# A change to a kernel

A Trainium2 kernel in raw Bass. Each change is traced through the code before it is run; then its result is given, and at the end why.

## The inputs

From the reference program:

~~~python
kernel_name = 'mk_dlrm_tower_d1_rec_r8_0c36bf'
~~~

The reference program's inputs, by name, type and shape:

~~~text
dense_ctx: float32 [2048, 16]
ids: int32 [2048, 16]
tbl_0: float32 [12500, 16]
tbl_1: float32 [1250, 16]
tbl_2: float32 [1000, 16]
tbl_3: float32 [1250, 16]
tbl_4: float32 [12500, 16]
tbl_5: float32 [125000, 16]
tbl_6: float32 [125000, 16]
tbl_7: float32 [125000, 16]
tbl_8: float32 [1250, 16]
tbl_9: float32 [1000, 16]
tbl_10: float32 [12500, 16]
tbl_11: float32 [1000, 16]
tbl_12: float32 [1250, 16]
tbl_13: float32 [12500, 16]
tbl_14: float32 [1250, 16]
tbl_15: float32 [1250, 16]
r_x0: float32 [2048, 39, 16]
W_top1: float32 [272, 512]
b_top1: float32 [512]
W_top2: float32 [512, 256]
b_top2: float32 [256]
W_top3: float32 [256, 1]
L0_rec_w: float32 [16, 16, 16]
L0_rec_alpha: float32 [624, 16]
L0_rec_hv: float32 [16, 16, 1]
~~~

## The kernel

This version passes the check below.

~~~python
from contextlib import ExitStack
import numpy as np
import concourse.bass as bass
from concourse import mybir
F32 = mybir.dt.float32
F32R = mybir.dt.float32r
F16 = mybir.dt.float16
BF16 = mybir.dt.bfloat16
I32 = mybir.dt.int32
ALU = mybir.AluOpType
ACT = mybir.ActivationFunctionType
AX_X = mybir.AxisListType.X
P = 128
VOCAB = [12500, 1250, 1000, 1250, 12500, 125000, 125000, 125000, 1250, 1000, 12500, 1000, 1250, 12500, 1250, 1250]
B, F, H, D, K = 2048, 39, 16, 16, 16
S = len(VOCAB)
E = S * D
REP = F
BLOCK = S * D
J = 8
ONE_HOT = [2, 9, 11, 1, 3, 8, 12, 14, 15]
GATHERED = [s for s in range(S) if s not in ONE_HOT]
RC = 125
ROWS = 2 * RC
DIGITS = [VOCAB[s] // ROWS for s in ONE_HOT]
DMAX = max(DIGITS)
NSMALL = len(ONE_HOT)
COLS = [2 * q * D for q in DIGITS]
COL0 = [sum(COLS[:n]) for n in range(NSMALL)]
W = sum(COLS)
PARTS = 3
TILES = B // P
HALF, QUARTER = B // 2, B // 4
GB = 256
TPG = GB // P
GROUPS = B // GB
QT = TILES // 4
HP = H // 2
F8 = -(-F // 8)
FM = 32
MC = J // 2
NC = MC + 1
EXW = MC * P + P
XLP = (NC + 1) // 2
N1, N2 = 512, 256
DC = 16
def first_value(f):
    return BLOCK * f // REP
def reads_late(f):
    return any(first_value(f) < (s + 1) * D and first_value(f) + J > s * D for s in ONE_HOT[-LATE:])
def spread_runs(chosen):
    runs = []
    for lo, hi in ((0, FM), (FM, F)):
        for odd in (0, 1):
            fs = [f for f in range(lo + odd, hi, 2) if chosen(f)]
            while fs:
                n = 1
                while n < len(fs) and fs[n] == fs[0] + 2 * n and first_value(fs[n]) == first_value(fs[0]) + 13 * n:
                    n += 1
                n -= n > 1 and first_value(fs[n - 1]) + J > E
                width = min(J, E - first_value(fs[0]))
                runs.append((fs[0], n, first_value(fs[0]), width))
                fs = fs[n:]
    return runs
LATE = 2
RUNS = spread_runs(lambda f: True)
assert not any(reads_late(f) for f in range(FM))
EARLY_RUNS, LATE_RUNS = spread_runs(lambda f: not reads_late(f)), spread_runs(reads_late)
FIRST_COLS = COL0[3]
LAST_COEF_AT = {4: 4, 6: 4, 8: 8}
HOTS_BEHIND_RELU = {2: (5,)}
HOTS_BEHIND_SPREAD = {1: (2,), 2: (6, 7)}
HOTS_BEHIND_Z = {1: (3, 4), 2: (8,)}
PREFETCH = 2
PIECES = 4
UNIT_STEPS = (1, 1, 2, 3, 3, 4, 5, 5, 6) + tuple(range(8, 26))
LAYER1_AT, LAYER2_AT = (0, 1), (2, 3)
ACT_HOTS = ((2, 4, 5, 7), tuple(range(2, NSMALL)))
def vector_hots(half, n):
    return sum(2 - (m in ACT_HOTS[h]) for h in range(half + 1) for m in range(NSMALL if h < half else n + 1))
def scalar_hots(half, n):
    return sum(m in ACT_HOTS[h] for h in range(half + 1) for m in range(NSMALL if h < half else n + 1))
def units_at(step):
    return [NSMALL + i for i, at in enumerate(UNIT_STEPS) if at == step]
def gathered_by(g):
    return 16 * TPG * len(GATHERED) * (g // 2 + 1)
def shape_constants():
    e = np.arange(F * BLOCK).reshape(F, D, D)
    first = np.array([first_value(f) for f in range(F)])[:, None, None, None]
    slot = (e[:, :, None, :] // REP) == first + np.arange(J)[None, None, :, None]
    slot_mask = np.zeros((F8 * 8, D, P), np.float32)
    slot_mask[0:F] = slot.reshape(F, D, P)
    slot_mask = slot_mask.reshape(F8, P, P).transpose(1, 0, 2).reshape(P, F8 * P)
    slot_block = (np.arange(P)[:, None] // D == np.arange(J)[None]).astype(np.float32)
    rows = np.arange(P)
    half = np.stack([rows // FM % 2 == 0, rows // FM % 2 == 1, rows // 64 == 0, rows // 64 == 1], 1)
    low_digit = np.arange(P)[:, None] + RC * np.arange(2)
    high_digit = np.broadcast_to(np.arange(DMAX), (P, DMAX))
    one = np.ones((P, 1))
    return slot_mask, np.concatenate([slot_block, half, low_digit, high_digit, one], 1).astype(np.float32)
def dlrm_tower(nc, ids, ids_d, small_tables, tables, x0_m, x0_l, dense_t, alpha, w_hv, w1z, w1d, w2, b2, w3,
               slot_mask, masks, y):
    with ExitStack() as ctx:
        def sb(name, shape, dt=F32):
            return ctx.enter_context(nc.sbuf_tensor(name, shape, dt))
        def sem(name):
            return ctx.enter_context(nc.semaphore(name))
        ident = sb("ident", [P, P])
        warm = sb("warm", [P, 2])
        ids_sb = sb("ids_sb", [P, TILES, S], I32)
        e_all = sb("e_all", [P, TILES * E])
        spread = sb("spread", [P, 2, TPG, EXW])
        x0_main = sb("x0_main", [P, 2, HP, GB])
        x0_last = sb("x0_last", [P, 2, HP, GB])
        prod = sb("prod", [P, NC, HP, GB])
        coef = sb("coef", [P, NC, HP, 2 * K])
        z_sb = sb("z_sb", [P, 2, 2, GB])
        h1_sb = sb("h1_sb", [P, N1 // P, GB])
        h2_sb = sb("h2_sb", [P, N2 // P, GB])
        y_sb = sb("y_sb", [P, GROUPS, GB // 4])
        dense_sb = sb("dense_sb", [P, B], F32R)
        w1z_sb = sb("w1z_sb", [P, 2, N1])
        w1d_sb = sb("w1d_sb", [P, N1], F32R)
        w2_sb = sb("w2_sb", [P, N1 // P, N2])
        b2_sb = sb("b2_sb", [P, N2 // P])
        w3_sb = sb("w3_sb", [P, N2 // P])
        masks_sb = sb("masks_sb", [P, J + 7 + DMAX])
        block_sb, half_sb = masks_sb[:, 0:J], masks_sb[:, J:J + 4]
        low_sb, high_sb = masks_sb[0:RC, J + 4:J + 6], masks_sb[:, J + 6:J + 6 + DMAX]
        one_sb = masks_sb[0:RC, J + 6 + DMAX:J + 7 + DMAX]
        parts = sb("parts", [RC, PARTS, W], BF16)
        onehot = sb("onehot", [RC, NSMALL, 2, HALF], BF16)
        low16 = sb("low16", [P, NSMALL * TILES], F16)
        low_h = sb("low_h", [P, NSMALL, HALF], F16)
        pick = sb("pick", [P, NSMALL * TILES, DMAX])
        picked = sb("picked", [P, 2, QT * DMAX * D])
        low_dram = nc.dram_tensor("low_dram", [2, NSMALL, HALF], F16, kind="Internal").ap()
        alpha_sb = sb("alpha_sb", [P, F8, K])
        w_hv_sb = sb("w_hv_sb", [P, K * H + K])
        wh_sb = sb("wh_sb", [P, K, H])
        bsum_sb = sb("bsum_sb", [P, F + 1, K])
        arena = prod[:, :, :, :].rearrange("p c h b -> p (c h b)")
        at = [0]
        def early(n):
            at[0] += n
            assert at[0] <= 3 * HP * GB
            return arena[:, at[0] - n:at[0]]
        wblock = prod[:, 3, :, :].rearrange("p h (j b) -> p (h j) b", b=H)
        wblock = wblock.rearrange("p (k j) h -> p k j h", k=K)
        blast = prod[:, 4, :, :].rearrange("p h (f j) -> p (h f) j", j=J)
        blast = blast.rearrange("p (k h f) j -> p k h f j", k=K, h=2)
        mask_sb = early(F8 * P)
        alpha_block = early(F8 * 8 * K).rearrange("p (c f k) -> p c f k", c=F8, f=8)
        table_sb = early(W)
        rest_sb = early(W)[0:RC, :]
        ids_i = early(2 * NSMALL * TILES).bitcast(I32).rearrange("p (a c) -> p a c", a=2)
        ids_f = early(2 * NSMALL * TILES).rearrange("p (a c) -> p a c", a=2)
        high = early(4 * NSMALL * TILES).rearrange("p (i a c) -> p i a c", i=2, a=2)
        dense_stage = x0_last[:, 1, :, :].rearrange("p h b -> p (h b)")
        dense_f = [dense_stage[:, a * HALF:(a + 1) * HALF] for a in range(2)]
        w1d_f = z_sb[:, 0, :, :].rearrange("p a b -> p (a b)")
        bank = [ctx.enter_context(nc.psum_tensor(f"bank{i}", [P, 512], F32)) for i in range(8)]
        z_ps = bank[0:2]
        t_ps = bank[2:4]
        h1_ps = bank[4:6]
        look_ps = bank[6:8]
        def value_bank(g, i):
            return t_ps[(XLP * g + i) % 2]
        h2_ps, y_ps = h1_ps[0], h1_ps[1]
        b_ps, c_ps, c4_ps = bank[0:2], bank[4], bank[5]
        prep_in = sem("prep_in")
        masks_in = sem("masks_in")
        coef_in = sem("coef_in")
        table_in = sem("table_in")
        mlp_in = sem("mlp_in")
        pads_done = sem("pads_done")
        dense_in = sem("dense_in")
        dense_high = sem("dense_high")
        dense_low = sem("dense_low")
        warm_ready = sem("warm_ready")
        ident_done = sem("ident_done")
        ids_in = sem("ids_in")
        digits_in = sem("digits_in")
        digit_step = sem("digit_step")
        low_ready = sem("low_ready")
        low_stored = sem("low_stored")
        low_in = [sem(f"low_in{i}") for i in range(NSMALL // 3)]
        pick_ready = sem("pick_ready")
        wh_done = sem("wh_done")
        alpha_spread = sem("alpha_spread")
        bsum_done = sem("bsum_done")
        bsum_copied = sem("bsum_copied")
        wblock_done = sem("wblock_done")
        blast_done = sem("blast_done")
        c_done = sem("c_done")
        coef_done = sem("coef_done")
        split_step = sem("split_step")
        onehot_ready = sem("onehot_ready")
        distance_done = sem("distance_done")
        act_onehot = sem("act_onehot")
        onehot_used = sem("onehot_used")
        picked_out = sem("picked_out")
        looked_up = sem("looked_up")
        gathered = [sem(f"gathered{i}") for i in range(2)]
        main_in = [sem(f"main_in{i}") for i in range(2)]
        last_in = [sem(f"last_in{i}") for i in range(2)]
        spread_ready = sem("spread_ready")
        late_spread = sem("late_spread")
        transposed = sem("transposed")
        product_ready = sem("product_ready")
        contracted = sem("contracted")
        z_ready = sem("z_ready")
        h1_summed = sem("h1_summed")
        h1_ready = sem("h1_ready")
        h2_summed = sem("h2_summed")
        h2_ready = sem("h2_ready")
        y_summed = sem("y_summed")
        y_ready = sem("y_ready")
        stored = sem("stored")
        PREP_LOADS, MLP_LOADS, DENSE_LOADS = 2, 4, 2
        block = ctx.enter_context(nc.Block())
        @block.sync
        def _(sp):
            sp.dma_start(ids_i, ids_d).then_inc(digits_in, 16)
            sp.dma_start(masks_sb[:, :], masks).then_inc(masks_in, 16)
            sp.dma_start(w_hv_sb[:, :], w_hv.unsqueeze(0).broadcast_to([J, D, K * H + K])).then_inc(coef_in, 16)
            sp.dma_start(alpha_sb[:, :, :], alpha.rearrange("(c p) k -> p c k", p=P)).then_inc(prep_in, 16)
            sp.dma_start(mask_sb, slot_mask).then_inc(prep_in, 16)
            sp.dma_start(table_sb, small_tables).then_inc(table_in, 16)
            def load_low(a, tables):
                if a > 0:
                    sp.wait_ge(onehot_ready, vector_hots(0, NSMALL - 1))
                    if ACT_HOTS[0]:
                        sp.wait_ge(act_onehot, scalar_hots(0, NSMALL - 1))
                for n in tables:
                    sp.dma_start(low_h[:, n:n + 3, :].rearrange("p n b -> p (n b)"),
                                 low_dram[a, n:n + 3, :].rearrange("n b -> (n b)").unsqueeze(0).broadcast_to(
                                     [P, 3 * HALF])).then_inc(low_in[n // 3], 16)
            sp.wait_ge(low_stored, 16)
            load_low(0, (0, 3, 6))
            def load_main(g, p):
                for j in range(2):
                    sp.dma_start(x0_main[64 * j:64 * j + 2 * FM, p, :, :].rearrange("r (q h) b -> r q (h b)", q=PIECES),
                                 x0_m[g].rearrange("q r c -> r q c")).then_inc(main_in[p], 16)
            def load_last(g, p):
                out = x0_last[:, p, :, :].rearrange("r (q h) b -> r q (h b)", q=PIECES)
                for q in range(PIECES):
                    sp.dma_start(out[:, q, :], x0_l[g, q].unsqueeze(1).broadcast_to(
                        [2 * 8, J, HP * GB // PIECES])).then_inc(last_in[p], 16)
            sp.dma_start(dense_stage, dense_t).then_inc(dense_in, 16)
            sp.dma_start(w1d_f, w1d).then_inc(dense_in, 16)
            load_main(0, 0)
            load_last(0, 0)
            load_main(1, 1)
            sp.wait_ge(gathered[1], gathered_by(1))
            sp.dma_start(w1z_sb[:, :, :], w1z.rearrange("(a p) n -> p a n", p=P)).then_inc(mlp_in, 16)
            sp.dma_start(w2_sb[:, :, :], w2.rearrange("(a p) n -> p a n", p=P)).then_inc(mlp_in, 16)
            sp.dma_start(w3_sb[:, :], w3).then_inc(mlp_in, 16)
            sp.wait_ge(dense_low, 4)
            load_last(1, 1)
            for g in range(2, GROUPS):
                sp.wait_ge(product_ready, NC * (g - 2) + MC)
                if g == 2:
                    load_low(1, (0,))
                if g == 3:
                    load_low(1, (3, 6))
                load_main(g, g % 2)
                sp.wait_ge(product_ready, NC * (g - 1))
                if g == 2:
                    sp.wait_ge(gathered[0], gathered_by(2))
                load_last(g, g % 2)
            sp.wait_ge(y_ready, GROUPS)
            sp.dma_start(y.rearrange("(g q b) a -> q g (b a)", g=GROUPS, q=4), y_sb[0:97:32, :, :]).then_inc(stored, 16)
            sp.wait_ge(stored, 16)
        @block.gpsimd
        def _(pool):
            pool.dma_start(ids_sb[:, :, :], ids).then_inc(ids_in, 16)
            pool.memset(ident[:, :], 0.0).then_inc(ident_done, 1)
            pool.wait_ge(ident_done, 1)
            pool.affine_select(out=ident[:, :], in_=ident[:, :], compare_op=ALU.not_equal, fill=1.0, base=0,
                               pattern=[[-1, P]], channel_multiplier=1).then_inc(ident_done, 1)
            pool.wait_ge(ids_in, 16)
            for g in range(GROUPS):
                if g >= 2:
                    pool.wait_ge(gathered[g % 2], gathered_by(g - 2))
                for t in range(g * TPG, (g + 1) * TPG):
                    for s in GATHERED:
                        pool.indirect_dma_start(
                            out=e_all[:, t * E + s * D:t * E + (s + 1) * D], out_offset=None,
                            in_=tables[s], in_offset=bass.IndirectOffsetOnAxis(ap=ids_sb[:, t, s:s + 1], axis=0),
                        ).then_inc(gathered[g % 2], 16)
        @block.scalar
        def _(act):
            act.wait_ge(warm_ready, 1)
            act.activation(warm[:, 1:2], warm[:, 0:1], ACT.Copy)
            act.dma_start(b2_sb[:, :], b2).then_inc(mlp_in, 16)
            def spread_weights():
                act.wait_ge(wh_done, 1)
                act.wait_ge(masks_in, 16)
                for j in range(J):
                    last = act.activation(wblock[:, :, j, :], wh_sb[:, :, :], ACT.Copy, scale=block_sb[:, j:j + 1])
                last.then_inc(wblock_done, 1)
            def scalar_onehot(half, n):
                act.wait_ge(low_in[n // 3], 16 * (half + 1))
                if half > 0:
                    act.wait_ge(onehot_used, NSMALL + n + 1)
                act.activation(onehot[:, n, 1, :], low_h[0:RC, n, :], ACT.Abs, scale=-1.0,
                               bias=low_sb[:, 1:2]).then_inc(distance_done, 1)
                act.wait_ge(distance_done, scalar_hots(half, n))
                act.activation(onehot[:, n, 1, :], onehot[:, n, 1, :], ACT.Relu, scale=-1.0,
                               bias=one_sb).then_inc(act_onehot, 1)
            def spread_sums():
                act.wait_ge(bsum_done, 1)
                act.activation(bsum_sb[:, FM:FM + 8, :], b_ps[1][:, 0:8 * K].rearrange("p (f k) -> p f k", k=K),
                               ACT.Copy).then_inc(bsum_copied, 1)
                act.activation(bsum_sb[:, 0:FM, :], b_ps[0][:, :].rearrange("p (f k) -> p f k", k=K),
                               ACT.Copy).then_inc(bsum_copied, 1)
                act.wait_ge(bsum_copied, 1)
                for j in range(J):
                    last = act.activation(
                        blast[:, :, :, :, j],
                        bsum_sb[:, FM:FM + 8, :].rearrange("p f k -> p k f").unsqueeze(2).broadcast_to([P, K, 2, 8]),
                        ACT.Copy, scale=block_sb[:, j:j + 1])
                last.then_inc(blast_done, 1)
            def copy_coef():
                act.wait_ge(c_done, 2)
                for h in range(2):
                    act.activation(coef[:, 0:MC, :, h * K:(h + 1) * K].rearrange("p c a k -> p (c a) k"),
                                   c_ps[:, :].rearrange("p (k c) -> p c k", k=K), ACT.Copy, scale=half_sb[:, h:h + 1])
                    last = act.activation(coef[:, MC, :, h * K:(h + 1) * K],
                                          c4_ps[:, 0:K * H].rearrange("p (k a h) -> p h a k", k=K, h=2)[:, h],
                                          ACT.Copy, scale=half_sb[:, 2 + h:3 + h])
                last.then_inc(coef_done, 1)
            act.wait_ge(low_ready, 1)
            act.dma_start(low_dram.rearrange("u n b -> (u n b)").rearrange("(p c) -> p c", p=P), low16[:, :]).then_inc(low_stored, 16)
            spread_weights()
            spread_sums()
            def round_dense():
                act.wait_ge(dense_in, 16 * DENSE_LOADS)
                for a in range(2):
                    act.activation(dense_sb[:, a * HALF:(a + 1) * HALF], dense_f[a], ACT.Copy).then_inc(dense_high, 1)
                act.activation(w1d_sb[:, :], w1d_f, ACT.Copy).then_inc(dense_high, 1)
            def copy_runs(g, p, runs):
                last = None
                for f0, count, i0, width in runs:
                    for odd in range(2):
                        src = window(g, i0, count, width)
                        if f0 < FM:
                            dst = spread[:, p, :, 0:MC * P].rearrange("p t (j h f) -> p t j h f", j=J, h=2)[
                                :, :, 0:width, odd, f0:f0 + 2 * count - 1:2]
                        else:
                            dst = spread[:, p, :, MC * P:EXW].rearrange("p t (h f j) -> p t h f j", h=2, f=8)[
                                :, :, odd, f0 - FM:f0 - FM + 2 * count - 1:2, 0:width].rearrange("p t f j -> p t j f")
                        last = act.activation(dst, src, ACT.Copy)
                return last
            def spread_group(g, p):
                act.wait_ge(gathered[p], gathered_by(g))
                if g == 0:
                    act.wait_ge(looked_up, NSMALL - LATE)
                    copy_runs(g, p, EARLY_RUNS).then_inc(spread_ready, 1)
                act.wait_ge(looked_up, NSMALL * (g // 2 + 1))
                if g == 0:
                    copy_runs(g, p, LATE_RUNS).then_inc(late_spread, 1)
                else:
                    copy_runs(g, p, RUNS).then_inc(spread_ready, 1)
            def window(g, i0, count, width):
                first = e_all[:, g * TPG * E + i0:g * TPG * E + i0 + 1]
                return bass.AP(first.tensor, first.offset, [list(first.ap[0]), [E, TPG], [1, width], [13, count]])
            def relu1(m, i):
                act.wait_ge(h1_summed, 2 * m + (i + 1))
                act.activation(h1_sb[:, 2 * i:2 * i + 2, :],
                               h1_ps[i][:, :].rearrange("p (a b) -> p a b", a=2), ACT.Relu).then_inc(h1_ready, 1)
            def relu2(m):
                act.wait_ge(h2_summed, m + 1)
                if m == 0:
                    act.wait_ge(mlp_in, 16 * MLP_LOADS)
                for a in range(2):
                    act.activation(h2_sb[:, a, :], h2_ps[:, a * GB:(a + 1) * GB], ACT.Relu,
                                   bias=b2_sb[:, a:a + 1]).then_inc(h2_ready, 1)
            def copy_y(m):
                act.wait_ge(y_summed, m + 1)
                act.activation(y_sb[:, m, :], y_ps[:, 0:GB // 4], ACT.Copy).then_inc(y_ready, 1)
            def copy_z(g, p):
                act.wait_ge(contracted, NC * (g + 1))
                if g == 0:
                    act.wait_ge(dense_low, 4)
                for a in range(2):
                    act.activation(z_sb[:, p, a, :], z_ps[p][:, a * GB:(a + 1) * GB], ACT.Copy).then_inc(z_ready, 1)
            for n in ACT_HOTS[0]:
                scalar_onehot(0, n)
            round_dense()
            act.wait_ge(pads_done, 1)
            spread_group(0, 0)
            copy_coef()
            for g in range(GROUPS):
                p = g % 2
                for c in range(NC):
                    for i in range(2):
                        if g > 0 and c == LAYER1_AT[i]:
                            relu1(g - 1, i)
                            if i == 0:
                                for n in HOTS_BEHIND_RELU.get(g, ()):
                                    scalar_onehot(1, n)
                if g < GROUPS - 1:
                    spread_group(g + 1, 1 - p)
                for n in HOTS_BEHIND_SPREAD.get(g, ()):
                    scalar_onehot(1, n)
                if g > 0:
                    relu2(g - 1)
                    copy_y(g - 1)
                copy_z(g, p)
                for n in HOTS_BEHIND_Z.get(g, ()):
                    scalar_onehot(1, n)
            for i in range(2):
                relu1(GROUPS - 1, i)
            relu2(GROUPS - 1)
            copy_y(GROUPS - 1)
        @block.vector
        def _(dve):
            dve.memset(warm[:, 0:1], 0.0).then_inc(warm_ready, 1)
            def split_dense():
                dve.wait_ge(dense_high, 3)
                for a in range(2):
                    cols = slice(a * HALF, (a + 1) * HALF)
                    dve.tensor_tensor(dense_sb[64:P, cols], dense_f[a][64:P, :], dense_sb[64:P, cols],
                                      ALU.subtract).then_inc(dense_low, 1)
                for q in (32, 96):
                    dve.tensor_tensor(w1d_sb[q:q + 32, :], w1d_f[q:q + 32, :], w1d_sb[q:q + 32, :],
                                      ALU.subtract).then_inc(dense_low, 1)
            def find_digits():
                dve.wait_ge(digits_in, 16)
                dve.tensor_copy(ids_f, ids_i).then_inc(digit_step, 1)
                dve.wait_ge(digit_step, 1)
                dve.tensor_scalar(high[:, 1, :, :], ids_f, float(ROWS), None, ALU.is_ge).then_inc(digit_step, 1)
                for q in range(2, DMAX):
                    dve.wait_ge(digit_step, q)
                    dve.scalar_tensor_tensor(high[:, q % 2, :, :], ids_f, float(ROWS * q), high[:, 1 - q % 2, :, :],
                                             ALU.is_ge, ALU.add).then_inc(digit_step, 1)
                dve.wait_ge(digit_step, DMAX)
                dve.scalar_tensor_tensor(low16[:, :], high[:, 1 - DMAX % 2, 0, :], float(-ROWS), ids_f[:, 0, :], ALU.mult,
                                         ALU.add).then_inc(low_ready, 1)
            def make_pick():
                dve.wait_ge(masks_in, 16)
                dve.tensor_tensor(pick[:, :, :], high[:, 1 - DMAX % 2, 1, :].unsqueeze(2).broadcast_to([P, NSMALL * TILES, DMAX]),
                                  high_sb.unsqueeze(1).broadcast_to([P, NSMALL * TILES, DMAX]),
                                  ALU.is_equal).then_inc(pick_ready, 1)
            def split_tables(part, cols):
                rows, rest = table_sb[0:RC, cols], rest_sb[:, cols]
                dve.tensor_copy(parts[:, 0, cols], rows).then_inc(split_step, 1)
                dve.wait_ge(split_step, 4 * part + 1)
                dve.tensor_tensor(rest, rows, parts[:, 0, cols], ALU.subtract).then_inc(split_step, 1)
                dve.wait_ge(split_step, 4 * part + 2)
                dve.tensor_copy(parts[:, 1, cols], rest).then_inc(split_step, 1)
                dve.wait_ge(split_step, 4 * part + 3)
                dve.tensor_tensor(parts[:, 2, cols], rest, parts[:, 1, cols], ALU.subtract).then_inc(split_step, 1)
            def spread_alpha():
                dve.wait_ge(prep_in, 16 * PREP_LOADS)
                dve.tensor_tensor(alpha_block, alpha_sb[:, :, :].unsqueeze(2).broadcast_to([P, F8, 8, K]),
                                  block_sb.unsqueeze(1).unsqueeze(3).broadcast_to([P, F8, 8, K]),
                                  ALU.mult).then_inc(alpha_spread, 1)
            def multiply_weights():
                dve.wait_ge(coef_in, 16)
                dve.tensor_tensor(wh_sb[:, :, :], w_hv_sb[:, 0:K * H].rearrange("p (k h) -> p k h", k=K),
                                  w_hv_sb[:, K * H:].unsqueeze(2).broadcast_to([P, K, H]), ALU.mult).then_inc(wh_done, 1)
            def make_onehot(i):
                n, u = i % NSMALL, i // NSMALL
                if u % 2 > 0:
                    return
                dve.wait_ge(low_in[n // 3], 16 * (u // 2 + 1))
                if u > 0:
                    dve.wait_ge(onehot_used, i - NSMALL + 1)
                for c in range(1 if n in ACT_HOTS[u // 2] else 2):
                    dve.tensor_scalar(onehot[:, n, c, :], low_h[0:RC, n, :], low_sb[:, c:c + 1], None,
                                      ALU.is_equal).then_inc(onehot_ready, 1)
            def pick_rows(i):
                n, u = i % NSMALL, i // NSMALL
                q, s = DIGITS[n], ONE_HOT[n]
                dve.wait_ge(onehot_used, i + 1)
                if i >= 2:
                    dve.wait_ge(looked_up, i - 1)
                found = picked[:, i % 2, 0:QT * q * D].rearrange("p (t d q) -> p t d q", t=QT, q=q)
                at = n * TILES + u * QT
                dve.tensor_tensor(found, look_ps[i % 2][:, 0:QT * q * D].rearrange("p (t d q) -> p t d q", t=QT, q=q),
                                  pick[:, at:at + QT, 0:q].unsqueeze(2).broadcast_to([P, QT, D, q]),
                                  ALU.mult).then_inc(picked_out, 1)
                dve.wait_ge(picked_out, i + 1)
                dve.tensor_reduce(
                    e_all[:, :].rearrange("p (t i) -> p t i", i=E)[:, u * QT:(u + 1) * QT, s * D:(s + 1) * D],
                    found, AX_X, ALU.add).then_inc(looked_up, 1)
            find_digits()
            pads = spread[:, :, :, MC * P:EXW].rearrange("p a t (h c) -> p (a t) h c", h=2)
            dve.memset(pads[:, :, :, (F - FM) * J - 1:64], 0.0).then_inc(pads_done, 1)
            multiply_weights()
            spread_alpha()
            make_pick()
            dve.wait_ge(table_in, 16)
            split_tables(0, slice(0, FIRST_COLS))
            dve.wait_ge(split_step, 4)
            split_tables(1, slice(FIRST_COLS, W))
            for n in range(PREFETCH):
                make_onehot(n)
            dve.wait_ge(pick_ready, 1)
            dve.wait_ge(low_ready, 1)
            for n in range(NSMALL):
                pick_rows(n)
                if n + PREFETCH < NSMALL:
                    make_onehot(n + PREFETCH)
            split_dense()
            for i in units_at(0):
                make_onehot(i)
            dve.wait_ge(bsum_done, 1)
            for g in range(GROUPS):
                p = g % 2
                dve.wait_ge(main_in[p], 32 * (g // 2 + 1))
                for c in range(NC):
                    if c == MC:
                        dve.wait_ge(last_in[p], 16 * PIECES * (g // 2 + 1))
                    dve.wait_ge(transposed, XLP * g + (c // 2 + 1))
                    if g > 0:
                        dve.wait_ge(contracted, NC * (g - 1) + (c + 1))
                    if g == 0 and c == 3:
                        dve.wait_ge(c_done, 2)
                    x0 = x0_main if c < MC else x0_last
                    dve.tensor_tensor(prod[:, c, :, :], x0[:, p, :, :],
                                      value_bank(g, c // 2)[:, c % 2 * GB:(c % 2 + 1) * GB].unsqueeze(1).broadcast_to(
                                          [P, HP, GB]), ALU.mult).then_inc(product_ready, 1)
                    for i in units_at(NC * g + c):
                        pick_rows(i)
                    for i in units_at(NC * g + c + 1):
                        make_onehot(i)
        @block.tensor
        def _(pe):
            def sum_alpha():
                pe.wait_ge(prep_in, 16 * PREP_LOADS)
                pe.wait_ge(alpha_spread, 1)
                for c in range(F8):
                    last = pe.matmul(b_ps[c // 4][:, c % 4 * P:(c % 4 + 1) * P], mask_sb[:, c * P:(c + 1) * P],
                                     alpha_block[:, c, :, :].rearrange("p f k -> p (f k)"), start=True, stop=True)
                last.then_inc(bsum_done, 1)
            def main_coef(k):
                for j in range(2):
                    for odd in range(2):
                        row = 64 * j + 32 * odd
                        last = pe.matmul(c_ps[row:row + FM, k * MC * HP:(k + 1) * MC * HP], bsum_sb[:, 0:FM, k],
                                         wblock[:, k, j::2, odd::2], start=True, stop=True)
                if k == K - 1:
                    last.then_inc(c_done, 1)
            def last_coef(k):
                last = pe.matmul(c4_ps[:, k * H:(k + 1) * H], blast[:, k, :, :, :].rearrange("p h f j -> p (h f j)"),
                                 wh_sb[:, k, :], start=True, stop=True)
                if k == K - 1:
                    last.then_inc(c_done, 1)
            def look_up(i):
                n, u = i % NSMALL, i // NSMALL
                w = DIGITS[n] * D
                if i >= 2:
                    pe.wait_ge(picked_out, i - 1)
                pe.wait_ge(onehot_ready, vector_hots(u // 2, n))
                if scalar_hots(u // 2, n) > 0:
                    pe.wait_ge(act_onehot, scalar_hots(u // 2, n))
                for t in range(QT):
                    at = (u % 2 * QT + t) * P
                    for c in range(2):
                        for part in range(PARTS):
                            col = COL0[n] + c * w
                            last = pe.matmul(look_ps[i % 2][:, t * w:(t + 1) * w], onehot[:, n, c, at:at + P],
                                             parts[:, part, col:col + w], start=(t == 0 and c == 0 and part == 0),
                                             stop=(c == 1 and part == PARTS - 1), skip_group_check=True)
                last.then_inc(onehot_used, 1)
            sum_alpha()
            pe.wait_ge(bsum_copied, 2)
            pe.wait_ge(wblock_done, 1)
            for k in range(K):
                main_coef(k)
            pe.wait_ge(split_step, 4)
            made = 0
            for n in range(NSMALL):
                if n == 3:
                    pe.wait_ge(split_step, 8)
                look_up(n)
                if n in LAST_COEF_AT:
                    pe.wait_ge(blast_done, 1)
                    for k in range(made, made + LAST_COEF_AT[n]):
                        last_coef(k)
                    made += LAST_COEF_AT[n]
            def transpose_values(g, i):
                p = g % 2
                if i == 0:
                    pe.wait_ge(spread_ready, g + 1)
                if i == 2:
                    if g == 0:
                        pe.wait_ge(late_spread, 1)
                    pe.wait_ge(product_ready, NC * g + 2)
                elif g > 0:
                    pe.wait_ge(product_ready, NC * (g - 1) + (MC, NC)[i])
                for c in range(2 * i, min(2 * i + 2, NC)):
                    for t in range(TPG):
                        col = c % 2 * GB + t * P
                        last = pe.transpose(value_bank(g, i)[:, col:col + P],
                                            spread[:, p, t, c * P:(c + 1) * P], ident[:, :])
                last.then_inc(transposed, 1)
            def contract(g, p, c):
                pe.wait_ge(product_ready, NC * g + (c + 1))
                for a in range(2):
                    for q in range(4):
                        last = pe.matmul(z_ps[p][32 * q:32 * q + 32, a * GB:(a + 1) * GB], coef[:, c, 4 * a + q, :],
                                         prod[:, c, 4 * a + q, :], start=(c == 0 and a == 0), stop=(c == NC - 1),
                                         skip_group_check=True)
                last.then_inc(contracted, 1)
            def layer1(m, p, i):
                if m > 0 and i == 0:
                    pe.wait_ge(y_ready, m)
                out = [h1_ps[i][:, a * GB:(a + 1) * GB] for a in range(2)]
                cols = [slice((2 * i + a) * P, (2 * i + a + 1) * P) for a in range(2)]
                if m == 0 and i == 0:
                    pe.wait_ge(dense_low, 4)
                    pe.wait_ge(mlp_in, 16 * MLP_LOADS)
                for a in range(2):
                    pe.matmul(out[a], w1d_sb[:, cols[a]], dense_sb[:, m * GB:(m + 1) * GB], start=(a == 0), stop=False,
                              skip_group_check=True)
                for k in range(2):
                    if i == 0:
                        pe.wait_ge(z_ready, 2 * m + k + 1)
                    for a in range(2):
                        last = pe.matmul(out[a], w1z_sb[:, k, cols[a]], z_sb[:, p, k, :], start=False, stop=(k == 1),
                                         skip_group_check=True)
                last.then_inc(h1_summed, 1)
            def layer2(m, i):
                out = [h2_ps[:, a * GB:(a + 1) * GB] for a in range(2)]
                cols = [slice(a * P, (a + 1) * P) for a in range(2)]
                pe.wait_ge(h1_ready, 2 * m + i + 1)
                for c in range(2 * i, 2 * i + 2):
                    for a in range(2):
                        last = pe.matmul(out[a], w2_sb[:, c, cols[a]], h1_sb[:, c, :], start=(c == 0 and a == 0),
                                         stop=(c == N1 // P - 1), skip_group_check=True)
                if i == 1:
                    last.then_inc(h2_summed, 1)
            def layer3(m):
                pe.wait_ge(h2_ready, 2 * m + 2)
                for a in range(2):
                    for q in range(4):
                        last = pe.matmul(y_ps[32 * q:32 * q + 1, 0:GB // 4], w3_sb[:, a:a + 1],
                                         h2_sb[:, a, q * (GB // 4):(q + 1) * (GB // 4)], start=(a == 0), stop=(a == 1))
                last.then_inc(y_summed, 1)
            pe.wait_ge(ident_done, 2)
            transpose_values(0, 0)
            transpose_values(0, 1)
            pe.wait_ge(coef_done, 1)
            for g in range(GROUPS):
                p = g % 2
                for c in range(NC):
                    for i in units_at(NC * g + c):
                        look_up(i)
                    contract(g, p, c)
                    if c == 1:
                        transpose_values(g, 2)
                    for i in range(2):
                        if g > 0 and c == LAYER1_AT[i]:
                            layer1(g - 1, 1 - p, i)
                        if g > 0 and c == LAYER2_AT[i]:
                            layer2(g - 1, i)
                    if g < GROUPS - 1 and c >= MC - 1:
                        transpose_values(g + 1, c - (MC - 1))
                if g > 0:
                    layer3(g - 1)
            m, p = GROUPS - 1, (GROUPS - 1) % 2
            layer1(m, p, 0)
            layer1(m, p, 1)
            layer2(m, 0)
            layer2(m, 1)
            layer3(m)
def kernel(dense_ctx, ids, r_x0, W_top1, b_top1, W_top2, b_top2, W_top3, L0_rec_w, L0_rec_alpha, L0_rec_hv, **tables):
    import numpy as _np
    import concourse.bacc as _bacc
    from concourse import mybir as _mybir
    from concourse.bass_utils import run_bass_kernel_spmd as _run
    flat = lambda a: _np.ascontiguousarray(_np.asarray(a))
    ids, w1, hv = flat(ids), flat(W_top1), flat(L0_rec_hv)
    slot_mask, masks = shape_constants()
    x0 = _np.zeros((B, FM + 8, H), _np.float32)
    x0[:, 0:F] = flat(r_x0)
    x0 = x0.reshape(GROUPS, GB, FM + 8, HP, 2).transpose(0, 4, 2, 3, 1)
    small = _np.concatenate([flat(tables[f"tbl_{s}"]).reshape(q, 2, RC, D).transpose(2, 1, 3, 0).reshape(RC, -1)
                             for s, q in zip(ONE_HOT, DIGITS)], 1)
    hot = ids[:, ONE_HOT]
    rows_to = lambda a, n: _np.concatenate([a, _np.zeros((n - a.shape[0],) + a.shape[1:], a.dtype)], 0)
    arrays = {
        "ids": flat(ids.reshape(TILES, P, S).transpose(1, 0, 2)),
        "ids_d": flat(_np.stack([hot.T.reshape(NSMALL, 2, HALF).transpose(1, 0, 2).reshape(P, NSMALL * TILES),
                                 hot.reshape(TILES, P, NSMALL).transpose(1, 2, 0).reshape(P, NSMALL * TILES)], 1)),
        **{f"tbl_{s}": flat(tables[f"tbl_{s}"]) for s in GATHERED},
        "x0_m": flat(x0[:, :, 0:FM].reshape(GROUPS, 2 * FM, PIECES, HP * GB // PIECES).transpose(0, 2, 1, 3)),
        "x0_l": flat(x0[:, :, FM:FM + 8].reshape(GROUPS, 2 * 8, PIECES, HP * GB // PIECES).transpose(0, 2, 1, 3)),
        "small_tables": rows_to(small, P),
        "dense_t": _np.tile(rows_to(_np.concatenate([flat(dense_ctx).T, _np.ones((1, B), _np.float32)], 0), 32), (4, 1)),
        "alpha": _np.concatenate([flat(L0_rec_alpha), _np.zeros(((8 * F8 - F) * S, K), _np.float32)], 0),
        "w_hv": _np.concatenate([flat(L0_rec_w).transpose(2, 0, 1).reshape(D, K * H), hv[:, :, 0].T], 1),
        "w1z": flat(w1[:K * H].reshape(K, H, N1).transpose(1, 0, 2).reshape(K * H, N1)),
        "w1d": _np.tile(rows_to(_np.concatenate([w1[K * H:], flat(b_top1)[None]], 0), 32), (4, 1)),
        "w2": flat(W_top2),
        "b2": flat(flat(b_top2).reshape(2, P).T),
        "w3": flat(flat(W_top3).reshape(2, P).T),
        "slot_mask": slot_mask,
        "masks": masks,
    }
    nc = _bacc.Bacc("TRN2", target_bir_lowering=False, num_devices=1)
    aps = {n: nc.dram_tensor(n, a.shape, _mybir.dt.from_np(a.dtype), kind="ExternalInput").ap() for n, a in arrays.items()}
    table_aps = {s: aps.pop(f"tbl_{s}") for s in GATHERED}
    y = nc.dram_tensor("y", (B, 1), _mybir.dt.float32, kind="ExternalOutput").ap()
    dlrm_tower(nc, tables=table_aps, y=y, **aps)
    return _run(nc, [arrays], core_ids=[0]).results[0]["y"]
~~~

## The check

Each version is built for the chip and then run in the instruction-level simulator with its race detector on. The run must end, and the outputs must be finite and agree with the reference within bounds. A version can fail by a data race, a semaphore race, a deadlock, NaN or inf, wrong values, a read of memory that it has not written, or a refusal by the build. The simulator fills memory that was never written with NaN and refuses most reads of bytes that still belong to an earlier tile.

## Change 1, to the kernel above

~~~diff
--- before.py
+++ after.py
@@ -280,7 +280,22 @@
             pool.affine_select(out=ident[:, :], in_=ident[:, :], compare_op=ALU.not_equal, fill=1.0, base=0,
                                pattern=[[-1, P]], channel_multiplier=1).then_inc(ident_done, 1)
             pool.wait_ge(ids_in, 16)
+            def split_dense():
+                pool.wait_ge(ident_done, 2)
+                pool.wait_ge(dense_high, 3)
+                for a in range(2):
+                    cols = slice(a * HALF, (a + 1) * HALF)
+                    if a > 0:
+                        pool.wait_ge(dense_low, a)
+                    pool.tensor_tensor(dense_sb[64:P, cols], dense_f[a][64:P, :], dense_sb[64:P, cols],
+                                       ALU.subtract).then_inc(dense_low, 1)
+                for i, q in enumerate((32, 96)):
+                    pool.wait_ge(dense_low, 2 + i)
+                    pool.tensor_tensor(w1d_sb[q:q + 32, :], w1d_f[q:q + 32, :], w1d_sb[q:q + 32, :],
+                                       ALU.subtract).then_inc(dense_low, 1)
             for g in range(GROUPS):
+                if g == 2:
+                    split_dense()
                 if g >= 2:
                     pool.wait_ge(gathered[g % 2], gathered_by(g - 2))
                 for t in range(g * TPG, (g + 1) * TPG):
@@ -418,15 +433,6 @@
         @block.vector
         def _(dve):
             dve.memset(warm[:, 0:1], 0.0).then_inc(warm_ready, 1)
-            def split_dense():
-                dve.wait_ge(dense_high, 3)
-                for a in range(2):
-                    cols = slice(a * HALF, (a + 1) * HALF)
-                    dve.tensor_tensor(dense_sb[64:P, cols], dense_f[a][64:P, :], dense_sb[64:P, cols],
-                                      ALU.subtract).then_inc(dense_low, 1)
-                for q in (32, 96):
-                    dve.tensor_tensor(w1d_sb[q:q + 32, :], w1d_f[q:q + 32, :], w1d_sb[q:q + 32, :],
-                                      ALU.subtract).then_inc(dense_low, 1)
             def find_digits():
                 dve.wait_ge(digits_in, 16)
                 dve.tensor_copy(ids_f, ids_i).then_inc(digit_step, 1)
@@ -505,7 +511,6 @@
                 pick_rows(n)
                 if n + PREFETCH < NSMALL:
                     make_onehot(n + PREFETCH)
-            split_dense()
             for i in units_at(0):
                 make_onehot(i)
             dve.wait_ge(bsum_done, 1)
~~~

### Trace

1. Hunks in order.
 - Hunk 1 (gpsimd): adds `split_dense` on Pool, called when `g == 2`, ahead of that trip's `gathered` wait. It touches `dense_sb`, `dense_f` (`x0_last[:, 1]`), `w1d_sb`, `w1d_f` (`z_sb[:, 0]`), and the semaphores `ident_done`, `dense_high` and `dense_low`.
 - Hunk 2 (vector): removes the DVE definition.
 - Hunk 3 (vector): removes the call between the first nine lookups and `units_at(0)`. The one wait that goes with it is `dve.wait_ge(dense_high, 3)`.

2. Operands of the new instructions. `dense_f[a][64:P, :]` is SBUF, [64, 1024] F32; `dense_sb[64:P, cols]` is SBUF, [64, 1024] F32R, both as second input and as output. The `w1d` pair is [32, 512], at partitions 32..63 and 96..127. No operand is PSUM, so the rule that GpSimd has no PSUM access is not touched. All three operands of each instruction start on the same partition (64, 32 or 96). Elements are 4 bytes. The shapes match: HALF = 1024 and N1 = 512. `dense_stage` is HP*GB = 2048 columns, and the two halves cover it. `w1d_f` is 2*256 = 512 columns. Elementwise add and subtract forms exist on GpSimd; the Trainium skill does not say whether a float32r output is treated differently there. The output stays declared F32R, which keeps the dtype the matmul reads unchanged. In-place use maps each element to itself, so no partition of one core depends on another core's.

3. Values. Before, the lower rows held `x - round(x)` on partitions 64..127 of `dense_sb`, and on 32..63 and 96..127 of `w1d_sb`. The slices, operand order and `ALU.subtract` are identical, so the four combinations of high and low parts formed over K = 128 are the same.

4. Are the inputs written and complete? `dense_f` and `w1d_f` come from the sync DMAs with `dense_in`, two times 16. ACT waits `dense_in` for 16 * DENSE_LOADS = 32, then runs two `dense_sb` copies and one `w1d_sb` copy, each incrementing `dense_high`. Only these three increment it, so value 3 means all three have completed, and DMA completion is ordered before them. Pool's `pool.wait_ge(dense_high, 3)` therefore orders its reads after both the DMA data and the ACT writes.

5. Semaphore values inside the Pool function. `ident_done`: memset gives 1, `affine_select` gives 2, and the wait for 2 is met by those alone. `dense_low`: a=0 has no wait and raises it to 1; a=1 waits 1 and raises it to 2; i=0 waits 2 and raises it to 3; i=1 waits 3 and raises it to 4. Each increment is issued only after the previous one landed, so the order is total and no wait can be met by a different increment. Pool is now the sole incrementer. The final value 4 equals every consumer's `wait_ge(dense_low, 4)`.

6. Do the consumers still stand behind the moved reads and writes? Three places overwrite or read these bytes.
 - Sync: `sp.wait_ge(dense_low, 4)` precedes `load_last(1, 1)`, which overwrites `dense_stage`.
 - ACT: `copy_z` with g == 0 waits 4 before writing `z_sb[:, 0]`, the bytes of `w1d_f`.
 - PE: `layer1` with m == 0, i == 0 waits 4 before the first read of `dense_sb` and `w1d_sb`. The i == 1 half is later in the same stream.
 Later writers follow these: `load_last(3, 1)` is after `load_last(1, 1)` on sync, and `copy_z(2, 0)` is after `copy_z(0, 0)` on ACT. `z_sb[:, 1]` and `x0_last[:, 0]` are other bytes. DVE reads `x0_last[:, 1]` for group 1 only after `last_in[1]` reaches 64, which needs `load_last(1, 1)`.

7. What else did DVE's removed `dense_high` wait order? Being past it, DVE knew that ACT had finished `spread_weights`, `spread_sums` and the half-0 one-hots. Does a later DVE write depend on that? The `prod` writes do alias preparation data.
 - c = 0..2 overlay the arena. `mask_sb` and `alpha_block` are read by PE in `sum_alpha`; DVE still waits `bsum_done`, and that matmul group waited on `prep_in` and `alpha_spread`. The tables and `rest_sb` are read on DVE; PE waits `split_step` 8 at n == 3 and then raises `onehot_used`, which `pick_rows(3)` awaits. `high` and the id arrays are covered by `pick_ready` and `low_ready`.
 - c = 3 overlays `wblock`, read by `main_coef`; c = 4 overlays `blast`, read by `last_coef`. DVE waits `c_done` 2 at c == 3. PE waited `wblock_done` and `blast_done` before those reads, so ACT's writes are ordered too.
 The arena does not rely on the lost wait.

8. One-hots after the removal. `units_at(0)` is empty, since the smallest step is 1. Units 9..17 have u = 1 and return at once. The first real DVE one-hot later is i = 18, u = 2. It waits `low_in[0]` for 32 and `onehot_used` for 10. `low_in[0]` reaches 32 only through `load_low(1, (0,))`, which waits `onehot_ready` and `act_onehot` for the whole half 0. For n = 18..26 mod 9, DVE rewrites `c = 0` for n in 2..8 and both halves for 0 and 1, and `onehot_used` covers PE's reads. ACT never wrote the n = 0, 1 slots.

9. Can Pool's new block hang? Pool reaches g == 2 after issuing 2 * 14 = 28 indirect DMAs, with no wait in g = 0 or 1 beyond `ids_in`. It then needs `dense_high` 3. ACT gets there through `low_ready`, `wh_done`, `bsum_done`, `low_in[0..2]` first loads, and `dense_in`. Sync issues the dense loads before its `gathered[1]` wait for 224; those 14 group-1 gathers are already issued by Pool when it blocks. None of ACT's waits before `round_dense` needs Pool or `dense_low`.

10. Who waits on Pool now? Sync stalls at `dense_low` 4, which delays group-1 last loads; DVE group 0 uses `x0_last[:, 0]`, already loaded. ACT at `copy_z(0, 0)` comes after `spread_group(1, 1)`, which needs `gathered[1]` 224, already issued. PE group 0 runs without `dense_low`. Pool resumes with its wait for `gathered_by(0)` = 224 and issues group 2, which `spread_group(2, 0)` in trip g = 1 then needs. Trips 3 to 7 are unchanged: g = 7 waits `gathered[1]` for `gathered_by(5)` = 672. No cycle forms.

11. Gather neighbours. Group-0 and group-1 gathers may still be in flight during the subtractions. They write `e_all`, which the split does not touch, and read `ids_sb`. Sharing the SBUF port with DVE costs time only.

12. Weighing. The riskiest new accesses are Pool's in-place write of `dense_sb`, closed before by `pool.wait_ge(dense_high, 3)` and after by PE's `pe.wait_ge(dense_low, 4)`, and its read of `dense_f`, closed by sync's `sp.wait_ge(dense_low, 4)`. The remaining doubt is float32r as a GpSimd output type, on which the Trainium skill does not say. The forecast is that the version passes.

Verdict before the run: it passes the check (chance of passing: 86 in 100).

### Result

The version failed with a data race.

~~~text
RaceCondition: Serialization hazard (Pool instruction with Q7 core 4 reading SBUF partitions 64-79 then Pool instruction with Q7 core 0 reading SBUF partitions 64-79): the earlier instruction completes at semaphore $135 >= 224 and engine Pool has only waited for $135 >= 0 when the current instruction issues; two Q7 cores both reading, or both writing, the same 16 SBUF partitions at the same time can corrupt data and hang the Pool engine (seen on trn2 hardware). Make the Pool engine wait for the earlier instruction's completion before it issues the current one.
Earlier instruction:
I-190 :  PL DMACopy out=[dt.float32@e_all_set+464:[[4096, 128], [1, 16]]] in=[dt.float32@tbl_13_set:[[16, 12500], [1, 16]], dt.int32@ids_sb_set+29:[[256, 128], [1, 1]], R[Pool_last_index_188]] queue=qPoolDynamic mode=Copy oob_is_err=True cce_op=AluOpType.bypass single_packet=False ant_dge_precooked=False  update:S[gathered0]+=16
Current instruction:
I-235 :  PL TensorTensor wait:S[dense_high]>=3 out=[dt.float32r@dense_sb_set+131072:[[2048, 64], [1, 1024]]] in=[dt.float32@x0_last_set+264192:[[4096, 64], [1, 1024]], dt.float32r@dense_sb_set+131072:[[2048, 64], [1, 1024]]] op=AluOpType.subtract  update:S[dense_low]++1
~~~

## Trying a fix

The message pairs I-190, the group-0 gather from `tbl_13` at `t` = 1, with I-235, `split_dense`'s first subtraction. The gather's offsets start at partition 0, so core 4 reads 64-79; the subtraction starts at partition 64, so core 0 reads them. Seven tables times `TPG` = 2 give 14 gathers per group, 14 * 16 = 224, yet Pool has waited only for 0 on $135, `gathered0`. The call at `g == 2` precedes the `gathered` wait. Group 1's gathers, on `gathered[1]`, have the same fault, and `gathered_by(1)` is also 224. The slip recurs behind the split: group 2's gathers can overlap the last subtraction, at partition 96. One repair is both gather waits before the split and `dense_low` 4 after it. Waits there keep the split on Pool with its slices.

~~~diff
--- before.py
+++ after.py
@@ -283,4 +283,6 @@
             def split_dense():
                 pool.wait_ge(ident_done, 2)
+                for i in range(2):
+                    pool.wait_ge(gathered[i], gathered_by(i))
                 pool.wait_ge(dense_high, 3)
                 for a in range(2):
@@ -297,4 +299,5 @@
                 if g == 2:
                     split_dense()
+                    pool.wait_ge(dense_low, 4)
                 if g >= 2:
                     pool.wait_ge(gathered[g % 2], gathered_by(g - 2))
~~~

All 28 earlier gathers finish before the first subtraction, each subtraction already waits for the one before, and group 2's gathers start after `dense_low` 4. The new waits count only increments that Pool has already issued, and neither semaphore can exceed its awaited value at that point, so no cycle or ambiguous count arises. The remaining risk is a fault hidden behind this one, such as the float32r subtraction on Pool giving other values; it looks small. Chance of passing: 90 in 100.

The patched version passed the check.

The run confirms that the three added waits together satisfy the check, with values still within bounds. It does not test each wait alone, and the patched version was not run on a chip. The patch cures the fault and keeps the split on Pool. It gives up the overlap of the subtractions with the gathers of groups 0 and 1 before them and of group 2 behind them. The printed `gathered[0]` wait at `g == 2` is now redundant.

## Why change 1 failed

The deciding rule comes from the message: two Q7 cores must not both read, or both write, the same 16 partitions at once, so Pool has to wait for the earlier instruction's completion. The Trainium skill supplies the neighbouring fact that successive Pool instructions are no barrier between cores. Before the change the four subtractions ran on DVE, and Pool ran no compute behind its gathers. A chip would be exposed, since the hazard is real on trn2.

The trace in hindsight. Step 11 went wrong. It noted that group-0 and group-1 gathers "may still be in flight during the subtractions" and "read `ids_sb`", then closed with "Sharing the SBUF port with DVE costs time only." It compared tensors and looked at the DVE port, but not at which Q7 core serves which partitions in the two Pool instructions.

Step 2 had the other half: operands start at "64, 32 or 96", and "no partition of one core depends on another core's". That considered one instruction alone and took a common start as sufficient.

Step 9 even stated that the gathers were issued with no wait beyond `ids_in`, and step 10 put the wait for 224 after the split. Together these show the missing order in front of the split. Step 10 also let group 2's gathers follow without a wait for `dense_low` 4, the order that the patched version adds behind it. The doubt kept in step 12, float32r output on GpSimd, was not what the run stopped on, and the patched version passes with that output. The recounted numbers 28, 224 and 672 hold.

To carry over. When compute is moved onto Pool with operands that start at another partition than those of neighbouring Pool instructions, list the earlier Pool instructions still in flight and the later ones that may start before it ends, indirect gathers with their index reads included. Check that Pool waits for completion on both sides wherever different Q7 cores would both read, or both write, the same 16 partitions, even if the tensors differ.
